# Causal cross-attention followed by a feed-forward layer routed through three trees

A Trainium2 kernel in raw Bass, and a series of changes to it. Each change is traced through the code, then its result is given.

The kernel runs 16 batches of 256 tokens through a software pipeline: each engine executes `step(b, b // 2, b % 2)` for 19 steps, and a step works on several batches at different stages. SP loads inputs, stacks the split query and key parts through DRAM and zeroes the pages of `xs_dram`; PE computes scores, weighted sums and transposes in PSUM; ACT takes exponentials and copies; DVE takes maxima, norms and tree decisions; Pool masks and scatters rows into `xs_dram`. A tail then reads the pages back in quads into `xb`, multiplies them by the leaf weights and gathers the results. Most buffers have two slots picked by `b % 2`, and counting semaphores order the engines: 16 per DMA, 1 per compute instruction that signals. `zeroed[0]` and `zeroed[1]` count the even and odd zeroing batches from 4 on, and `scatter(m, tree)` for m of 1 and above waits for the count that includes batch m + 3.

## The inputs

The reference program's inputs, by name, type and shape:

~~~text
x: float32 [16, 256, 256]
ctx_1024: float32 [16, 256, 256]
L0_xattn_w_q: float32 [256, 256]
L0_xattn_w_k: float32 [256, 256]
L0_xattn_w_v: float32 [256, 256]
L0_xattn_w_o: float32 [256, 256]
L0_ffn_q_node_w: float32 [15, 256]
L0_ffn_q_node_b: float32 [15]
L0_ffn_q_w1: float32 [16, 256, 64]
L0_ffn_q_b1: float32 [16, 64]
L0_ffn_q_w2: float32 [16, 64, 256]
L0_ffn_q_b2: float32 [16, 256]
L0_ffn_k_node_w: float32 [15, 256]
L0_ffn_k_node_b: float32 [15]
L0_ffn_k_w1: float32 [16, 256, 64]
L0_ffn_k_b1: float32 [16, 64]
L0_ffn_k_w2: float32 [16, 64, 256]
L0_ffn_k_b2: float32 [16, 256]
L0_ffn_v_node_w: float32 [15, 256]
L0_ffn_v_node_b: float32 [15]
L0_ffn_v_w1: float32 [16, 256, 64]
L0_ffn_v_b1: float32 [16, 64]
L0_ffn_v_w2: float32 [16, 64, 256]
L0_ffn_v_b2: float32 [16, 256]
~~~

## The kernel

This version passes the check below. Parts that the changes do not touch are left out, as marked.

~~~python
from contextlib import ExitStack
import concourse.bass as bass
import numpy as np
from concourse import mybir
FP, BF, FR, I32 = mybir.dt.float32, mybir.dt.bfloat16, mybir.dt.float32r, mybir.dt.int32
ALU, ACT, AX = mybir.AluOpType, mybir.ActivationFunctionType, mybir.AxisListType
P = 128
NB, S, D = 16, 256, 256
T = S // P
C = D // P
NH = 16
DK = D // NH
HQ = 32 // DK
PARTS = 4
KS = PARTS * DK
KM = KS + 2
TREES, LEAVES, NODES, HID = 3, 16, 15, 64
TL = TREES * LEAVES
RUN = P
NTOK = NB * S
BLOCKS = (NTOK - LEAVES) // RUN + LEAVES
BLOCKS += -BLOCKS % 8
ROWS = BLOCKS * RUN
EPS = 1e-5
NEG = -3.0e38
SC = DK ** -0.5
SC2 = D ** -0.5
PAIRS = NH // 2
STACKS = 4
QP, KP = 3, 2
UNLOADS = 16 * (QP + KP)
LAG = 3
RING = 3
NAL = 25
PIECES = 4
FIRST = 8
U = 4
UP = 4
XB = 8
QB = XB // 2
PAIRB = BLOCKS // 2
QUADB = BLOCKS // 4
W2, B1 = C * HID, C * HID + D
WROW = B1 + 1
def build(nc, x, ctxT, wqT, wkT, wvT, woT, nodeT, nodeb, leafw1, leafw2, out):
    ctx = ExitStack()
    scope = ExitStack()
    with ctx:
        def sb(name, shape, dt=FP, at=ctx):
            return at.enter_context(nc.sbuf_tensor(name, shape, dt))
        def sem(name):
            return ctx.enter_context(nc.semaphore(name))
        def sems(name, n=2):
            return [sem(f"{name}{i}") for i in range(n)]
        xs_dram = [nc.dram_tensor(f"xs_dram{t}", [ROWS, D], FP, kind="Internal").ap() for t in range(TREES)]
        parts_dram = [nc.dram_tensor(f"parts_dram{i}", [2, C, QP, P, S], FP, kind="Internal").ap() for i in range(2)]
        ys_dram = [nc.dram_tensor(f"ys_dram{t}", [ROWS, D], FP, kind="Internal").ap() for t in range(TREES)]
        x1_dram = nc.dram_tensor("x1_dram", [NTOK, D], FP, kind="Internal").ap()
# ... lines 59 to 84 left out
        pairs = [ctx.enter_context(nc.psum_tensor(f"banks{i}", [P, 2, 512], FP)) for i in range(4)]
        banks = [pairs[i // 2][:, i % 2, :] for i in range(8)]
        def at(name, shape, dt=FP):
            return sb(name, shape, dt, scope)
# ... lines 89 to 132 left out
        def carve(n, *shape):
            first = carved[0]
            carved[0] += n
            assert carved[0] <= 2 * LEAVES * WROW
            part = tables[:, first:first + n]
            return part.rearrange("p (t d) -> p t d", t=shape[0]) if shape else part
# ... lines 139 to 178 left out
        def ge(eng, semaphore, value):
            if not isinstance(value, int) or value > 0:
                eng.wait_ge(semaphore, value)
        def apart(eng):
            eng.sem_inc(passed)
        def pipeline(step):
            for b in range(NB + 3):
                step(b, b // 2, b % 2)
        def zero_from(b):
            return 3 * (b + 2) if b <= 4 else 18 + 2 * (b - 4)
        def by_page(ap):
            return ap.rearrange("(s g) d -> s g d", g=BLOCKS)
        def al(m, k):
            return NAL * m + k
        def scattered(eng, tree, m):
            eng.wait_ge(scat[tree][m % RING], 16 * T * (m // RING + 1))
        def st_banks(b, p):
            return S_BANKS if b == NB - 1 and p % 2 == 1 else ST_BANKS
        def has(b, k):
            return 0 <= b + k < NB
        def upto(b, k):
            return min(b + k + 1, NB)
        def ge_edge(eng, semaphore, b, k):
            ge(eng, semaphore, upto(b, k))
        NCONST = 3
        WARM, FILL, FILL_K, FILL_X = 36, 6, 24, 8
        IDLE = 14, 24, 30, 8, 16, 70, 80
        NALC = 11
# ... lines 207 to 209 left out
        def _(sp):
            def load_x(b, s):
                ge(sp, xn_done, T * (b - 1))
                sp.dma_start(xt[s][:], x[bass.ds(b * S, S), :].rearrange("(t p) d -> p t d", p=P)).then_inc(x_in[s], 16)
            def load_c(b, s):
                ge(sp, v_ps, b - 1)
                sp.dma_start(ct[s][:], ctxT[bass.ds(b * D, D), :].rearrange("(c p) k -> p c k", p=P)).then_inc(c_in[s], 16)
            def load_xr(b, s):
                ge(sp, x1_sb, b - 1)
                sp.dma_start(xr[s][:], x[bass.ds(b * S, S), :].rearrange("(t p) d -> p t d", p=P)).then_inc(xr_in[s], 16)
            def unload(b, n, s, m):
                hi, lo, hi_sem, lo_sem = ((q_hi, q_lo, qh_sb, ql_sb), (k_hi, k_lo, kh_sb, kl_sb))[m]
                if m == 0:
                    for r in range(4):
                        ge(sp, stacked[r][s], 16 * STACKS * n)
                sp.wait_ge(hi_sem, b + 1)
                sp.wait_ge(lo_sem, b + 1)
                for r, part in enumerate((hi, lo, hi) if m == 0 else (hi, lo)):
                    sp.dma_start(parts_dram[s][m, :, r].rearrange("c p k -> p c k"), part[s][:].bitcast(FP)).then_inc(unloaded[s], 16)
            def stack(b, s, r, ms=(0, 1)):
                ge(sp, st_ps, PAIRS * (b - 2) + 2 * r + 2)
                c, par = r // HQ, r % HQ
                hs = slice(4 * r, 4 * r + 4)
                for m, full in enumerate((q4, k4)):
                    src = parts_dram[s][m, c].rearrange("r (d e n) k -> e (r d) (n k)", e=HQ, n=4)[par]
                    if m in ms:
                        for x in range(2):
                            first = x * DK if m == 0 else 0
                            sp.dma_start(full[s][2 * DK * x:2 * DK * (x + 1), hs, :].bitcast(FP).rearrange("p h k -> p (h k)"),
                                         src[first:first + 2 * DK, :]).then_inc(stacked[r][s], 16)
            def zero_pages(b):
                k = 3 if b <= 3 else 2
                done = zeroed_first if b <= 3 else zeroed[b % 2]
                for tree in range(TREES):
                    sp.dma_start(by_page(xs_dram[tree])[:, zero_from(b):zero_from(b + 1), :],
                                 zero[:, 0:k * D].rearrange("p (r d) -> p r d", d=D)).then_inc(done, 16)
            def load_table(t, k):
                ls = slice(k * LEAVES // PIECES, (k + 1) * LEAVES // PIECES)
                sp.dma_start(wl[t][:, ls, 0:W2], leafw1[t, :, ls, :]).then_inc(wt_late[t], 16)
                sp.dma_start(wl[t][0:HID + 1, ls, W2:WROW], leafw2[t, :, ls, :]).then_inc(wt_late[t], 16)
                sp.dma_start(wl[t][HID + 1:P, ls, W2:WROW],
                             zero[HID + 1:P, 0:WROW - W2].unsqueeze(1).to_broadcast([P - HID - 1, LEAVES // PIECES, WROW - W2])
                             ).then_inc(wt_late[t], 16)
            def first_weights(k):
                ls = slice(k * LEAVES // FIRST, (k + 1) * LEAVES // FIRST)
                sp.dma_start(wl0[:, ls, 0:W2], leafw1[0, :, ls, :]).then_inc(wt_late[0], 16)
                if k == 0:
                    sp.wait_ge(w_pad, 1)
                sp.dma_start(wl0[0:HID + 1, ls, W2:WROW], leafw2[0, :, ls, :]).then_inc(wt_late[0], 16)
            def step(b, n, u):
                if b == NB - 1:
                    sp.wait_ge(ml_sb, b + 1)
                    sp.wait_ge(st_ps, PAIRS * (b - 1))
                    sp.dma_start(q4[u][KS + 1:KS + 2, :, :].bitcast(FP), m_lo[:].bitcast(FP)).then_inc(m_row, 16)
                if has(b, 3):
                    load_x(b + 3, 1 - u)
                if has(b, 1):
                    stack(b + 1, 1 - u, 2)
                if has(b, 1):
                    stack(b + 1, 1 - u, 3)
                if has(b, 2):
                    unload(b + 2, n + 1, u, 0)
                if b < NB:
                    zero_pages(b)
                if b == NB - 1:
                    sp.wait_ge(zeroed[0], 16 * TREES * (b // 2 - 1))
                    zero_pages(b + 1)
                if has(b, -1):
                    load_xr(b - 1, 1 - u)
                if has(b, -2):
                    ge(sp, x1_sb, b - 1)
                    sp.dma_start(x1_dram[bass.ds((b - 2) * S, S), :].rearrange("(t p) d -> p t d", p=P),
                                 x1[u][:]).then_inc(x1_out[u], 16)
                if has(b, 2):
                    sp.wait_ge(unloaded[u], UNLOADS * (n + 1) + 16 * QP)
                    unload(b + 2, n + 1, u, 1)
                    stack(b + 2, u, 0, ms=(0,))
                    sp.wait_ge(unloaded[u], UNLOADS * (n + 2))
                    stack(b + 2, u, 0, ms=(1,))
                if has(b, 3):
                    load_c(b + 3, 1 - u)
                if has(b, 2):
                    stack(b + 2, u, 1)
                if 0 <= b - 4 < FIRST:
                    first_weights(b - 4)
                if b == NB - 1:
                    sp.wait_ge(xn_done, T * NB)
                    sp.wait_ge(v_ps, NB)
                    for k in range(PIECES):
                        load_table(1, k)
                    for later in (b + 2, b + 3):
                        sp.wait_ge(zeroed[later % 2], 16 * TREES * (later // 2 - 2))
                        zero_pages(later)
                if b in (NB, NB + 1):
                    sp.wait_ge(st_ps, PAIRS * (NB - 1))
                    half = PIECES // 2
                    for k in range((b - NB) * half, (b - NB + 1) * half):
                        load_table(2, k)
            def ramp():
                for b in range(2):
                    load_x(b, b)
                    load_c(b, b)
                unload(0, 0, 0, 1)
                load_x(2, 0)
                sp.wait_ge(unloaded[0], 16 * KP)
                for r in range(4):
                    stack(0, 0, r, ms=(1,))
                unload(0, 0, 0, 0)
                sp.wait_ge(unloaded[0], UNLOADS)
                for r in range(2):
                    stack(0, 0, r, ms=(0,))
                unload(1, 0, 1, 1)
                for r in range(2, 4):
                    stack(0, 0, r, ms=(0,))
                sp.wait_ge(unloaded[1], 16 * KP)
                unload(1, 0, 1, 0)
                for r in range(2):
                    stack(1, 1, r, ms=(1,))
                load_c(2, 0)
# ... lines 329 to 332 left out
                for b in (-2, -1):
                    zero_pages(b)
            ramp()
            pipeline(step)
            for s in range(2):
                sp.wait_ge(x1_out[s], 16 * (NB // 2))
            def quad_rows(ap, q):
                return by_page(ap)[:, 4 * q:4 * q + 4, :]
            def load_quad(q):
                ge(sp, xbT_ps, 2 * (q - QB + 1))
                rows = quad_rows(xs_dram[q // QUADB], q % QUADB)
                if q == 0:
                    sp.dma_start(xb[0][:, 0:2, :], rows[:, 0:2, :]).then_inc(xb_first, 16)
                    sp.dma_start(xb[0][:, 2:4, :], rows[:, 2:4, :]).then_inc(xb_in[0], 16)
                else:
                    sp.dma_start(xb[q % QB][:], rows).then_inc(xb_in[q % QB], 16)
            def store_quad(q):
                sp.wait_ge(y_sb, 2 * (q + 1))
                sp.dma_start(quad_rows(ys_dram[q // QUADB], q % QUADB), yb[q % QB][:]).then_inc(y_out[q % QB], 16)
            sp.wait_ge(zeroed[0], 16 * TREES * 8)
            sp.wait_ge(zeroed[1], 16 * TREES * 7)
            for m in range(NB - RING, NB):
                scattered(sp, 0, m)
# ... lines 356 to 365 left out
            def rows(ap, b):
                return ap[bass.ds(b * S, S), :].rearrange("(t p) d -> p t d", p=P)
            def load_x1r(i, u):
                b = i * U + u
                ge(sp, res_sb, T * (b - U + 1))
                sp.dma_start(x1r[u][:], rows(x1_dram, b)).then_inc(x1r_in[u], 16)
            def store_final(i, u):
                b = i * U + u
                sp.wait_ge(res_sb, T * (b + 1))
                sp.dma_start(rows(out, b), res[u][:]).then_inc(r_out[u], 16)
# ... lines 376 to 387 left out
        def _(pe):
# ... lines 389 to 406 left out
            def scores_T(b, u, p):
# ... lines 408 to 413 left out
                elif p >= 2:
                    pe.wait_ge(exp_sb, PAIRS * b + p - 1)
                for e in range(2):
                    t, ps, q, k = 2 * p + e, st_banks(b, p)[:, e, :], q4[u], k4[u]
# ... lines 418 to 423 left out
                if b == NB - 1:
                    pe.wait_ge(maskT_ok, 2)
                    for e in range(2):
                        ps = st_banks(b, p)[:, e, :]
                        mm(ps[:, 0:P], identb[:], maskT[:], start=False, stop=False)
                        last = mm(ps[:, S:S + P], identb[:], maskT[:], start=False, stop=True)
                last.then_inc(st_ps, 1)
            def weigh(b, u, r):
                c, par = r // HQ, r % HQ
                pe.wait_ge(sel_sb if b < NB - 1 else exp_sb, PAIRS * b + 2 * r + 2)
                if r == 0:
                    pe.wait_ge(v_sb, b + 1)
                if r < HQ:
                    ge(pe, *((a_sb, HQ * (b - 1) + 1) if par == 0 else (aT_sb, b)))
                for kt in range(T):
                    for g in range(4):
                        t = 4 * r + g
                        last = mm(W_BANKS[par][32 * g:32 * g + 32, c * S + kt * P:c * S + S],
                                  vp[u][:, kt, t, :],
                                  pt[:, t, 0:S] if kt == 0 else pt[:, t, S:S + P],
                                  start=(kt == 0), stop=(kt == 1))
                last.then_inc(pv_ps, 1)
            def rows_of(b, par):
                pe.wait_ge(nd_sb, HQ * (b - 1) + par + 1)
                for t in range(T):
                    for c in range(C):
                        last = nc.tensor.transpose(W_BANKS[par][:, (t * C + c) * P:(t * C + c) * P + P],
                                                   nd[par][:, c * S + t * P:c * S + t * P + P], ident[:])
                last.then_inc(ndT_ps, 1)
            def rank(b, u):
                pe.wait_ge(oh_sb, b - 2)
                ge(pe, ml_sb, upto(b, 0))
                o = oh[1 - u]
                mm(G6[:, 128:128 + TL], trib[:], o[:, 0:TL], start=True, stop=True)
                mm(G6[:, 192:192 + TL], trib[:], o[:, TL:2 * TL], start=True, stop=False)
                mm(G6[:, 192:192 + TL], onesb[:], o[:, 0:TL], start=False, stop=True)
                mm(G6[:, 256:256 + TL], onesb[:], o[:, 0:TL], start=True, stop=False)
                mm(G6[:, 256:256 + TL], onesb[:], o[:, TL:2 * TL], start=False, stop=True
                   ).then_inc(rank_ps, 1)
            def maxima_T(b, u):
                pe.wait_ge(max_sb, PAIRS * (b + 1))
                ge(pe, xnT_sb, upto(b, 2))
                ge_edge(pe, sc_sb, b, -3)
                for t in range(T):
                    last = nc.tensor.transpose(G6[0:NH, t * P:t * P + P], mneg[u][:, t, :], ident[:])
                last.then_inc(mT_ps, 1)
            def warm(n):
                for _ in range(n):
                    mm(S_BANKS[:, 0, 0:P], onesb[:], onesb[:], start=True, stop=True)
            def step(b, n, u):
                for j in range(PAIRS):
                    if has(b, 1):
                        scores(b, n, u, j)
                    if j == 0 and b == NB - 1:
                        maxima_T(b, u)
                    if j >= LAG and has(b, 0):
                        scores_T(b, u, j - LAG)
                    if j < LAG and has(b, -1):
                        scores_T(b - 1, 1 - u, j + PAIRS - LAG)
                    if j == 6 and has(b, 0):
                        weigh(b, u, 0)
                    if j == 0 and b >= NB:
                        rank(b, u)
                        if b > NB:
                            warm(IDLE[2 if b == NB + 1 else 5])
                    if j in (0, 2, 4) and has(b, -1) and not (j == 0 and b == NB - 1):
                        weigh(b - 1, 1 - u, j // 2 + 1)
                    if j == 0 and has(b, 0) and b < NB - 1:
                        maxima_T(b, u)
                    if j == 0 and b == NB - 1:
                        weigh(b - 1, 1 - u, 1)
                    if j == 1 and has(b, 2):
                        pe.wait_ge(xnT_sb, b + 3)
                        ge(pe, x1_sb, upto(b, -2))
                        ge_edge(pe, v_sb, b, 0)
                        ge_edge(pe, kl_sb, b, 1)
                        project(G7, wq, lambda c: xnT[:, c * S:c * S + S]).then_inc(q_ps, 1)
                    if j == 2 and has(b, -3) and b < NB:
                        rank(b, u)
                    if j == 3 and has(b, 2):
                        pe.wait_ge(c_in[u], 16 * (n + 2))
                        pe.wait_ge(qh_sb, b + 3)
                        pe.wait_ge(ql_sb, b + 3)
                        project(G7, wk, lambda c: ct[u][:, c, :]).then_inc(k_ps, 1)
                    if j == 3 and has(b, -1):
                        rows_of(b, 0)
                    if j == 4 and has(b, -2):
                        pe.wait_ge(xn2_sb, T * (b - 1))
                        if has(b, -3):
                            pe.wait_ge(alloc, al(b - 3, 3))
                        ge_edge(pe, ml_sb, b, 0)
                        for t in range(T):
                            for c in range(C):
                                last = nc.tensor.transpose(G6[:, c * S + t * P:c * S + t * P + P],
                                                           xn2s[(b - 2) % RING][:, t, c * P:c * P + P], ident[:])
                        last.then_inc(xn2T_ps, 1)
                        if b == NB + 1:
                            warm(IDLE[3])
                    if j == 5 and has(b, 1):
                        pe.wait_ge(c_in[1 - u], 16 * (n + 1 + u))
                        pe.wait_ge(kh_sb, upto(b, 2))
                        pe.wait_ge(kl_sb, upto(b, 2))
                        ge_edge(pe, x1_sb, b, -2)
                        for t in range(T):
                            for c in range(C):
                                last = mm(G7[:, t * D:t * D + D], ct[1 - u][:, c, t * P:t * P + P], wv[:, c, :],
                                          start=(c == 0), stop=(c == C - 1))
                        last.then_inc(v_ps, 1)
                    if j == 5 and has(b, -1):
                        rows_of(b, 1)
                        if b == NB:
                            warm(IDLE[0])
                    if j == 6 and has(b, -1):
                        pe.wait_ge(a_sb, HQ * b)
                        for t in range(T):
                            for c in range(C):
                                last = nc.tensor.transpose(W_BANKS[1][:, c * S + t * P:c * S + t * P + P],
                                                           arow[:, t, c * P:c * P + P], ident[:])
                        last.then_inc(aT_ps, 1)
                    if j == 6 and has(b, -2):
                        pe.wait_ge(xn2T_sb, b - 1)
                        for t in range(T):
                            for c in range(C):
                                last = mm(G6[:, t * 64:t * 64 + TREES * NODES], xn2T[:, c * S + t * P:c * S + t * P + P],
                                          ndT[:, c, :], start=(c == 0), stop=(c == C - 1))
                        last.then_inc(node_ps, 1)
                        if b == NB + 1:
                            warm(IDLE[4])
                    if j == 7 and has(b, -1):
                        pe.wait_ge(aT_sb, b)
                        pe.wait_ge(v_sb, upto(b, 1))
                        ge_edge(pe, x1_sb, b, -2)
                        for t in range(T):
                            for c in range(C):
# ... lines 558 to 560 left out
                        if b == NB:
                            warm(IDLE[1])
                    if j == 7 and has(b, 3):
                        pe.wait_ge(xn_done, T * (b + 4))
                        ge(pe, sc_sb, upto(b, -2))
                        ge_edge(pe, ml_sb, b, 0)
                        ge_edge(pe, xnT_sb, b, 2)
                        for t in range(T):
                            for c in range(C):
                                last = nc.tensor.transpose(G6[:, c * S + t * P:c * S + t * P + P],
                                                           xn[1 - u][:, t, c * P:c * P + P], ident[:])
                        last.then_inc(xnT_ps, 1)
            def first_scores(j):
# ... lines 574 to 584 left out
            def transpose_in(b):
                pe.wait_ge(xn_done, T * (b + 1))
                ge(pe, xnT_sb, b)
                for t in range(T):
                    for c in range(C):
                        last = nc.tensor.transpose(G6[:, c * S + t * P:c * S + t * P + P],
                                                   xn[b % 2][:, t, c * P:c * P + P], ident[:])
                last.then_inc(xnT_ps, 1)
            def ramp():
                pe.wait_ge(ones_ok, 1)
                warm(WARM)
                pe.wait_ge(c_in[0], 16)
                pe.wait_ge(wk_in, 16)
                project(W_BANKS[0], wk, lambda c: ct[0][:, c, :]).then_inc(k_ps, 1)
                warm(FILL_K)
                pe.wait_ge(ident_ok, 3)
                transpose_in(0)
                warm(FILL_X)
                pe.wait_ge(xnT_sb, 1)
                pe.wait_ge(wq_in, 16)
                project(G7, wq, lambda c: xnT[:, c * S:c * S + S]).then_inc(q_ps, 1)
                pe.wait_ge(c_in[1], 16)
                project(W_BANKS[1], wk, lambda c: ct[1][:, c, :]).then_inc(k_ps, 1)
                transpose_in(1)
                warm(FILL)
                pe.wait_ge(xnT_sb, 2)
                pe.wait_ge(qh_sb, 1)
                pe.wait_ge(ql_sb, 1)
                project(G7, wq, lambda c: xnT[:, c * S:c * S + S]).then_inc(q_ps, 1)
                warm(FILL)
                pe.wait_ge(weights, 16 * 5)
                pe.wait_ge(qh_sb, 2)
                pe.wait_ge(ql_sb, 2)
                for t in range(T):
                    for c in range(C):
                        last = mm(G7[:, t * D:t * D + D], ct[0][:, c, t * P:t * P + P], wv[:, c, :],
                                  start=(c == 0), stop=(c == C - 1))
                last.then_inc(v_ps, 1)
                pe.wait_ge(mask_ok, 3)
                for j in range(PAIRS):
                    first_scores(j)
                    if j == 5:
                        transpose_in(2)
            ramp()
            pe.wait_ge(consts, NCONST)
            pipeline(step)
            pe.wait_ge(leafdiag_sb, TREES)
            pe.wait_ge(x1_sb, NB)
            mm(G7[:, 0:TREES * BLOCKS], onesb[:], leafdiag[:].rearrange("p r b -> p (r b)"),
               start=True, stop=True).then_inc(leaf_ps, 1)
            warm(IDLE[6])
            G = TREES * PAIRB
            def block_T(i, u):
                g = i * XB + u
                if isinstance(i, int) and g == 0:
                    pe.wait_ge(xb_first, 16)
                elif isinstance(i, int) and g == 1:
                    pe.wait_ge(xb_in[0], 16)
                elif u % 2 == 0:
                    pe.wait_ge(xb_in[u // 2], 16 * (i + 1))
                ge(pe, xbT_sb, g - 1)
                for c in range(C):
                    for e in range(2):
                        at0 = (c * 2 + e) * P
                        last = nc.tensor.transpose(banks[u % 2][:, at0:at0 + P], xb[u // 2][:, u % 2 * 2 + e, c * P:c * P + P], ident[:])
                last.then_inc(xbT_ps, 1)
            def block_h(i, u):
                g = i * XB + u
                pe.wait_ge(xbT_sb, g + 1)
                pe.wait_ge(w_cp, 2 * (g + 1))
                ge(pe, h_sb, 2 * (g - 1))
                for c in range(C):
                    for e in range(2):
                        last = mm(banks[2 + u % 2][e * HID:(e + 1) * HID, 0:P], wb[u % UP][:, e, c * HID:c * HID + HID],
                                  xbT[u % 2][:, c, e, :], start=(c == 0), stop=(c == C - 1))
                last.then_inc(h_ps, 1)
            def block_out(i, u):
                g = i * XB + u
                pe.wait_ge(h_sb, 2 * (g + 1))
                ge(pe, y_sb, g - 1)
                for e in range(2):
                    last = mm(banks[4 + u % 2][:, e * D:e * D + D], hT[u % 2][e][:], wb[u % UP][:, e, W2:W2 + D],
                              start=True, stop=True)
                last.then_inc(y_ps, 1)
            def blocks(i, more):
                for u in range(XB):
# ... lines 671 to 684 left out
            def transposes(i, u):
# ... lines 686 to 689 left out
                for ps, src, done, free in ((banks[0], q_all, tq_ps, qT_sb), (banks[1], k_all, tk_ps, kT_sb)):
                    ge(pe, free, b)
                    for t in range(T):
                        for c in range(C):
                            last = nc.tensor.transpose(ps[:, c * S + t * P:c * S + t * P + P],
                                                       src[:, b, t * D + c * P:t * D + c * P + P], ident[:])
                    last.then_inc(done, 1)
# ... lines 697 to 741 left out
        def _(act):
            def exps(b, p):
                act.wait_ge(st_ps, PAIRS * b + p + 1)
                if p % 2 == 0:
                    ge(act, pv_ps, 4 * (b - 1) + p // 2 + 1)
                nc.scalar.activation(pt[:, 2 * p:2 * p + 2, :], st_banks(b, p)[:, :, 0:S + P], ACT.Exp,
                                     scale=SC).then_inc(exp_sb, 1)
            def weighed(b, par):
                act.wait_ge(pv_ps, 4 * (b - 1) + 3 + par)
                ge(act, ndT_ps, HQ * (b - 2) + par + 1)
                nc.scalar.copy(nd[par][:], W_BANKS[par][:]).then_inc(nd_sb, 1)
            def step(b, n, u):
                for j in range(PAIRS):
                    if j == 0 and has(b, 2):
                        act.wait_ge(xnT_ps, b + 3)
                        ge(act, q_ps, b + 2)
                        nc.scalar.copy(xnT[:], G6[:]).then_inc(xnT_sb, 1)
                    if j == 2 and has(b, 2):
                        act.wait_ge(q_ps, b + 3)
                        ge(act, unloaded[u], UNLOADS * (n + 1))
                        nc.scalar.copy(q_hi[u][:].rearrange("p c k -> p (c k)"), G7[:]).then_inc(qh_sb, 1)
                    if j == 3 and has(b, -1):
                        weighed(b, 0)
                    if j == 7 and has(b, -1):
                        act.wait_ge(aT_ps, b)
                        ge(act, wo_ps, b - 1)
                        nc.scalar.copy(aT[:], W_BANKS[1][:]).then_inc(aT_sb, 1)
                    if j == 4 and has(b, 2):
                        act.wait_ge(k_ps, b + 3)
                        nc.scalar.copy(k_hi[u][:].rearrange("p c k -> p (c k)"), G7[:]).then_inc(kh_sb, 1)
                    if j == 5 and has(b, -1):
                        weighed(b, 1)
                    if j == 5 and has(b, -2):
                        act.wait_ge(xn2T_ps, b - 1)
                        ge(act, node_ps, b - 2)
                        nc.scalar.copy(xn2T[:], G6[:]).then_inc(xn2T_sb, 1)
                    if j == 6 and has(b, 1):
                        act.wait_ge(v_ps, b + 2)
                        ge(act, pv_ps, 4 * b)
                        nc.scalar.copy(vp[1 - u][:].rearrange("p t h c -> p (t h) c")[:, :, 0:DK],
                                       G7[:].rearrange("p (m c) -> p m c", c=DK)).then_inc(v_sb, 1)
                    if j >= LAG and has(b, 0):
                        exps(b, j - LAG)
                    if j < LAG and has(b, -1) and not (j == 1 and b == NB - 1):
                        exps(b - 1, j + PAIRS - LAG)
                    if j == 1 and has(b, 0):
                        act.wait_ge(mh_sb, b + 1)
                        ge(act, st_ps, PAIRS * (b - 1))
                        if b < NB - 1:
                            act.wait_ge(ml_sb, b + 1)
                        act.dma_start(q4[u][KS:KS + 1, :, :].bitcast(FP), m_hi[:].bitcast(FP)).then_inc(m_row, 16)
                        if b < NB - 1:
                            act.dma_start(q4[u][KS + 1:KS + 2, :, :].bitcast(FP), m_lo[:].bitcast(FP)).then_inc(m_row, 16)
                        else:
                            exps(b - 1, j + PAIRS - LAG)
# ... lines 797 to 801 left out
            def high(part, ps, ready, count, done):
                act.wait_ge(ready, count)
                nc.scalar.copy(part[:].rearrange("p c k -> p (c k)"), ps[:]).then_inc(done, 1)
            def ramp():
                high(k_hi[0], W_BANKS[0], k_ps, 1, kh_sb)
                act.wait_ge(xnT_ps, 1)
                nc.scalar.copy(xnT[:], G6[:]).then_inc(xnT_sb, 1)
                high(q_hi[0], G7, q_ps, 1, qh_sb)
                high(k_hi[1], W_BANKS[1], k_ps, 2, kh_sb)
                act.wait_ge(xnT_ps, 2)
                nc.scalar.copy(xnT[:], G6[:]).then_inc(xnT_sb, 1)
                high(q_hi[1], G7, q_ps, 2, qh_sb)
                act.wait_ge(vp_ones, 2)
                act.wait_ge(v_ps, 1)
                nc.scalar.copy(vp[0][:].rearrange("p t h c -> p (t h) c")[:, :, 0:DK],
                               G7[:].rearrange("p (m c) -> p m c", c=DK)).then_inc(v_sb, 1)
# ... lines 818 to 820 left out
            def copy_xT(i, u):
                g = i * XB + u
                act.wait_ge(xbT_ps, g + 1)
                ge(act, h_ps, g - 1)
                nc.scalar.copy(xbT[u % 2][:].rearrange("p c e k -> p (c e k)"), banks[u % 2][:]).then_inc(xbT_sb, 1)
# ... lines 826 to 853 left out
            def copy_qT(i, u):
                b = i * U + u
                act.wait_ge(tq_ps, b + 1)
                ge(act, s2_ps, b - 1)
                nc.scalar.copy(qT[u % 2][:], banks[0][:]).then_inc(qT_sb, 1)
# ... lines 859 to 880 left out
        def _(v):
# ... lines 882 to 890 left out
            def norm_out(b, s):
                v.wait_ge(rstd1, b + 1)
                ge(v, xnT_ps, b - 1)
                for t in range(T):
                    nc.vector.tensor_scalar(xn[s][:, t, :], xt[s][:, t, :], mv1[:, t, 0:1], rs1[:, t:t + 1],
                                            ALU.subtract, ALU.mult).then_inc(xn_done, 1)
            def divide(b, par):
                v.wait_ge(ndT_ps, HQ * (b - 1) + par + 1)
# ... lines 899 to 907 left out
            def low_part(b, u, hi, lo, hi_sem, lo_sem):
                v.wait_ge(hi_sem, b + 3)
                nc.vector.tensor_tensor(lo[u][:].rearrange("p c k -> p (c k)"), G7[:],
                                        hi[u][:].bitcast(FP).rearrange("p c k -> p (c k)"),
                                        ALU.subtract).then_inc(lo_sem, 1)
# ... lines 913 to 919 left out
            def max_rows(b):
                v.wait_ge(mT_ps, b + 1)
                ge(v, m_row, 32 * b)
                nc.vector.tensor_copy(m_hi[:], G6[0:NH, 0:S]).then_inc(mh_sb, 1)
                v.wait_ge(mh_sb, b + 1)
                nc.vector.tensor_tensor(m_lo[:], G6[0:NH, 0:S], m_hi[:].bitcast(FP), ALU.subtract).then_inc(ml_sb, 1)
            def residual_stats(b, u):
                v.wait_ge(x1_sb, b - 1)
# ... lines 928 to 934 left out
            def step(b, n, u):
                for j in range(PAIRS):
                    if j == 0 and b == NB - 1:
                        max_rows(b)
                    if j == 0 and has(b, -2):
                        residual(b, n, u)
                    if j == 6 and has(b, -1):
                        divide(b, 1)
                    if j == 7 and has(b, -2):
                        tree(b, n, u)
                    if has(b, 1):
                        v.wait_ge(s_ps, PAIRS * (b + 1) + j + 1)
                        if j == 0:
                            ge(v, mT_ps, b)
                        for t, cols in ((1, slice(0, S)), (0, slice(S, S + P))):
                            last = nc.vector.tensor_reduce(mneg[1 - u][:, t, 2 * j:2 * j + 2], S_BANKS[:, :, cols],
                                                           axis=AX.X, op=ALU.max, negate=True)
                        last.then_inc(max_sb, 1)
                    if j == 0 and has(b, -2):
                        residual_stats(b, u)
                    if j == 0 and has(b, 0) and b < NB - 1:
                        max_rows(b)
                    if j == 0 and b >= NB:
                        for part in (3, 4):
                            allocate(b - 3, part)
                    if j == 2 and has(b, 2):
                        low_part(b, u, q_hi, q_lo, qh_sb, ql_sb)
                    if j == 2 and has(b, -2):
                        v.wait_ge(rstd2, b - 1)
                        ge(v, xn2T_ps, b - 3)
                        if b - 2 >= RING:
                            for r in range(TREES):
                                scattered(v, r, b - 2 - RING)
                        for t in range(T):
                            nc.vector.tensor_scalar(xn2s[(b - 2) % RING][:, t, :], x1[u][:, t, :], mv2[:, t, 0:1],
                                                    rs2[:, t:t + 1], ALU.subtract, ALU.mult).then_inc(xn2_sb, 1)
                    if j >= 3 and has(b, -3) and b < NB:
                        allocate(b - 3, j)
                    if j == 2 and b >= NB:
                        for part in (5, 6):
                            allocate(b - 3, part)
                    if j == 3 and has(b, 3):
                        norm_in(b + 3, n + 1 + u, 1 - u)
                    if j == 4 and has(b, 2):
                        low_part(b, u, k_hi, k_lo, kh_sb, kl_sb)
                    if j == 4 and has(b, -1):
                        divide(b, 0)
                    if j == 5 and has(b, 3):
                        norm_out(b + 3, 1 - u)
            def tree(b, n, u):
                v.wait_ge(node_ps, b - 1)
                nc.vector.tensor_tensor(sc[:], G6[:, 0:128].rearrange("p (t m) -> p t m", t=T)[:, :, 0:TREES * NODES],
                                        ndb[:], ALU.add).then_inc(sc_sb, 1)
                v.wait_ge(sc_sb, b - 1)
                scr = sc[:].rearrange("p t (r m) -> p (t r) m", m=NODES)
                nc.vector.tensor_scalar(g2[:, :, :, 1], scr, 0.0, None, ALU.is_ge).then_inc(g_step, 1)
                nc.vector.tensor_scalar(g2[:, :, :, 0], scr, 0.0, None, ALU.is_lt).then_inc(g_step, 1)
                v.wait_ge(g_step, 2 * (b - 1))
                R = T * TREES
# ... lines 994 to 1007 left out
            def allocate(m, j):
                s = m % 2
                tt, ts, stt = nc.vector.tensor_tensor, nc.vector.tensor_scalar, nc.vector.scalar_tensor_tensor
                def by_half(tile):
                    return tile[:].unsqueeze(1).to_broadcast([P, T, TL])
                if j == 3:
# ... lines 1014 to 1017 left out
                    tt(rk[:], G6[:, 128:256].rearrange("p (t m) -> p t m", t=T)[:, :, 0:TL], by_half(cnt[s]),
                       ALU.add).then_inc(alloc, 1)
                    stt(cnt_i[:], G6[:, 256:256 + TL], float(RUN - 1), cnt[s][:], ALU.add, ALU.add).then_inc(alloc, 1)
                    tt(cnt[1 - s][:], G6[:, 256:256 + TL], cnt[s][:], ALU.add).then_inc(alloc, 1)
                if j == 4:
                    v.wait_ge(alloc, al(m, 2))
# ... lines 1024 to 1070 left out
            def low(hi, lo, ps, hi_sem, count, lo_sem):
                v.wait_ge(hi_sem, count)
                nc.vector.tensor_tensor(lo[:].rearrange("p c k -> p (c k)"), ps[:],
                                        hi[:].bitcast(FP).rearrange("p c k -> p (c k)"), ALU.subtract).then_inc(lo_sem, 1)
            def first_maxima(j):
                v.wait_ge(s_ps, j + 1)
                two = ST_BANKS if j % 2 else S_BANKS
                for t, cols in ((1, slice(0, S)), (0, slice(S, S + P))):
                    last = nc.vector.tensor_reduce(mneg[0][:, t, 2 * j:2 * j + 2], two[:, :, cols],
                                                   axis=AX.X, op=ALU.max, negate=True)
                last.then_inc(max_sb, 1)
            def ramp():
                norm_in(0, 0, 0)
# ... lines 1084 to 1125 left out
            K = PAIRB // XB
            for tree in range(TREES):
                v.wait_ge(wt_late[tree], 32 * FIRST if tree == 0 else 48 * PIECES)
                for u in range(XB):
                    take_weights(tree, tree * K, u)
# ... lines 1131 to 1133 left out
            def copy_kT(i, u):
                b = i * U + u
                v.wait_ge(tk_ps, b + 1)
                ge(v, s2_ps, b - 1)
                nc.vector.tensor_copy(kT[u % 2][:], banks[1][:]).then_inc(kT_sb, 1)
# ... lines 1139 to 1178 left out
        def _(gp):
            pool = nc.gpsimd
            pool.memset(ident[:], 0.0).then_inc(ident_ok, 1)
            pool.memset(onesb[:], 1.0).then_inc(ones_ok, 1)
            pool.memset(mhalf[:], -0.5).then_inc(ident_ok, 1)
# ... lines 1184 to 1191 left out
            gp.wait_ge(ident_ok, 3)
            pool.tensor_copy(identb[:], ident[:]).then_inc(mask_ok, 1)
            def late_consts():
                for tile, value in ((cnt[0], 0.0), (pages[0], 0), (ends[0], 0.0), (shift[0], 0.0), (owner, 0.0), (smask, 1.0)):
# ... lines 1196 to 1217 left out
            def select(b, p):
                gp.wait_ge(exp_sb, PAIRS * b + p + 1)
                apart(gp)
                for cols in (slice(0, P), slice(S, S + P)):
# ... lines 1222 to 1225 left out
            def scatter(m, tree):
                if m == 0:
                    gp.wait_ge(zeroed_first, 16 * TREES * 6)
                else:
                    gp.wait_ge(zeroed[(m + 3) % 2], 16 * TREES * ((m + 1) // 2))
                gp.wait_ge(alloc, al(m, NAL))
                for t in range(T):
# ... lines 1233 to 1235 left out
            def step(b, n, u):
                for j in range(PAIRS):
                    if j in (0, 2, 4) and has(b, -4) and b < NB - 1:
                        scatter(b - 4, j // 2)
                    if j == 1 and has(b, -2):
                        rsqrt(b - 2, aggr2, mv2, ve2, var2, rs2, rstd2, (xn2_sb, T * (b - 2)))
                    if j == 2 and b >= NB:
                        for tree in range(TREES):
                            scatter(b - 3, tree)
                    if j == 4 and has(b, 3):
                        rsqrt(b + 3, aggr1, mv1, ve1, var1, rs1, rstd1, (xn_done, T * (b + 3)))
                    if j >= LAG and has(b, 0) and b < NB - 1:
                        select(b, j - LAG)
                    if j < LAG and has(b, -1) and b < NB:
                        select(b - 1, j + PAIRS - LAG)
                    if j == 6 and b == NB - 1:
                        for m in (b - 4, b - 3):
                            for tree in range(TREES):
                                scatter(m, tree)
# ... lines 1255 to 1299 left out
def kernel(**a):
# ... lines 1301 to 1310 left out
    def by_dim(w):
        return w.reshape(D, C, NH // C, DK).transpose(0, 1, 3, 2).reshape(D, D)
# ... lines 1313 to 1322 left out
    args = {k: nc.dram_tensor(k, v.shape, mybir.dt.from_np(v.dtype), kind="ExternalInput").ap()
            for k, v in arrays.items()}
    out = nc.dram_tensor("out", (NTOK, D), FP, kind="ExternalOutput").ap()
# ... lines 1326 to 1329 left out
~~~

## The check

Each version is built for the chip and then run in the instruction-level simulator with its race detector on. The run must end, and the outputs must be finite and agree with the reference within bounds. A version can fail by a data race (a PSUM bank conflict among them), a semaphore race, a deadlock, NaN or inf, wrong values, a read of memory that it has not written, or a refusal by the build. The simulator fills memory that was never written with NaN and refuses most reads of bytes that still belong to an earlier tile.

## Change 1, to the kernel above

~~~diff
--- before.py
+++ after.py
@@ -258,6 +258,15 @@
                 sp.dma_start(wl0[0:HID + 1, ls, W2:WROW], leafw2[0, :, ls, :]).then_inc(wt_late[0], 16)
             def step(b, n, u):
                 if b == NB - 1:
+                    sp.wait_ge(xn_done, T * NB)
+                    sp.wait_ge(v_ps, NB)
+                    for k in range(PIECES):
+                        load_table(1, k)
+                if b == NB:
+                    sp.wait_ge(st_ps, PAIRS * (NB - 1))
+                    for k in range(PIECES):
+                        load_table(2, k)
+                if b == NB - 1:
                     sp.wait_ge(ml_sb, b + 1)
                     sp.wait_ge(st_ps, PAIRS * (b - 1))
                     sp.dma_start(q4[u][KS + 1:KS + 2, :, :].bitcast(FP), m_lo[:].bitcast(FP)).then_inc(m_row, 16)
@@ -269,11 +278,7 @@
                     stack(b + 1, 1 - u, 3)
                 if has(b, 2):
                     unload(b + 2, n + 1, u, 0)
-                if b < NB:
-                    zero_pages(b)
-                if b == NB - 1:
-                    sp.wait_ge(zeroed[0], 16 * TREES * (b // 2 - 1))
-                    zero_pages(b + 1)
+                zero_pages(b)
                 if has(b, -1):
                     load_xr(b - 1, 1 - u)
                 if has(b, -2):
~~~

The change adds load_table calls for wl[1] at the top of SP's step NB - 1 and for wl[2] in step NB, and runs zero_pages(b) in every step. Two things are to be checked: whether every zero_pages write to an xs_dram page lands before any scatter into it, and whether all writes to wl[1] and wl[2] have landed once wt_late reaches 48 * PIECES.

Each `zero_pages` call adds 3 x 16 = 48. When SP reaches the kept loop `for later in (b + 2, b + 3):` in step 15, `zeroed[0]` has been given batches 4, 6, ..., 14, that is 6 x 48 = 288, because batch 16 now belongs to step 16. For `later` = 18 the kept wait asks for 48 x (9 - 2) = 336. The missing 48 come from `zero_pages(16)`, behind this wait on SP itself, so SP would hang there.

An earlier line of that step breaks first. The added block issues `load_table(1, k)` for four pieces and the kept block issues the same four again; its waits, `xn_done` at 32 and `v_ps` at 16, were already met. Nothing waits on `wt_late[1]` between. DMAs on one queue are pipelined and a later one may write before an earlier one has, so the two passes write `wl[1]` unordered, a data race.

Both carry equal bytes, but each pass adds 4 x 3 x 16 = 192. `48 * PIECES` is 192, which a mixture of the passes can reach with part of the table missing.

Verdict: it fails with a data race.

Result: the version failed with a data race.

~~~text
RaceCondition: Single-core race (core 0)
WRITE(tables) without proper synchronization with prior op WRITE(tables) that updates wt_late1 to 16, but this WRITE only waited on wt_late1 >= 0. Both are SDMA packets (numbered per (queue, engine) ring, over the whole run, in the order their producers registered them): prior is packets on HWDGE queue of SP (qSPDynamicHW) engines 0,1,2,3,4,5,6,7,8,9,10,11,12,13,14,15 (#462 on engine 0); current is packets on HWDGE queue of SP (qSPDynamicHW) engines 0,1,2,3,4,5,6,7,8,9,10,11,12,13,14,15 (#480 on engine 0): same ring (engine 0), but no packet from #462 up to (not including) #480 carries DMB or  [cut]
[cut]
~~~

## Change 2, to the kernel above

~~~diff
--- before.py
+++ after.py
@@ -484,12 +484,15 @@
                         weigh(b, u, 0)
                     if j == 0 and b >= NB:
                         rank(b, u)
-                        if b > NB:
-                            warm(IDLE[2 if b == NB + 1 else 5])
                     if j in (0, 2, 4) and has(b, -1) and not (j == 0 and b == NB - 1):
                         weigh(b - 1, 1 - u, j // 2 + 1)
-                    if j == 0 and has(b, 0) and b < NB - 1:
-                        maxima_T(b, u)
+                    if j == 0 and has(b, 0):
+                        pe.wait_ge(max_sb, PAIRS * (b + 1))
+                        ge(pe, xnT_sb, upto(b, 2))
+                        ge_edge(pe, sc_sb, b, -3)
+                        for t in range(T):
+                            last = nc.tensor.transpose(G6[0:NH, t * P:t * P + P], mneg[u][:, t, :], ident[:])
+                        last.then_inc(mT_ps, 1)
                     if j == 0 and b == NB - 1:
                         weigh(b - 1, 1 - u, 1)
                     if j == 1 and has(b, 2):
@@ -517,8 +520,6 @@
                                 last = nc.tensor.transpose(G6[:, c * S + t * P:c * S + t * P + P],
                                                            xn2s[(b - 2) % RING][:, t, c * P:c * P + P], ident[:])
                         last.then_inc(xn2T_ps, 1)
-                        if b == NB + 1:
-                            warm(IDLE[3])
                     if j == 5 and has(b, 1):
                         pe.wait_ge(c_in[1 - u], 16 * (n + 1 + u))
                         pe.wait_ge(kh_sb, upto(b, 2))
~~~

The change drops two warm calls from the tensor engine's step and writes the body of maxima_T inline at j == 0 for every b that has(b, 0) admits. Two things are to be checked: whether every transpose of mneg into G6 is ordered against max_rows reading G6 in step NB - 1, and whether no later instruction depends on what the dropped warm calls wrote to S_BANKS.

In step 15 the kept line `if j == 0 and b == NB - 1:` calls `maxima_T(b, u)`, whose last transpose raises `mT_ps` to 16. The new block is not limited by `b < NB - 1`, so at the same j it transposes `mneg[u]` into `G6[0:NH, ...]` again. Its waits, `max_sb` at 128, `xnT_sb` at 16 and `sc_sb` at 13, were passed by the first call.

On DVE, `max_rows(15)` waits for `mT_ps` at 16, which the first call alone supplies, and reads `G6[0:NH, 0:S]` twice, raising `mh_sb` and `ml_sb`. The second block waits for neither, so PE writes partitions 0 to 15 of that bank unordered against DVE's reads. The values rewritten are the same, but the Trainium skill's page "PSUM — Partial Sum Buffer" states that two engines on one bank and quadrant at once collide and that colliding reads return wrong data.

The dropped `warm` calls fall in steps NB + 1 and NB + 2, after the last `scores_T` in step NB. `warm` raises no semaphore, so no count depends on it.

Verdict: it fails with a data race.

Result: the version failed with a data race.

~~~text
PsumBankConflict: PSUM bank conflict (core 0): DVE READ(banks3) and the earlier PE WRITE(banks3) both use PSUM bank 6, partitions 0-31, and nothing orders them: the earlier instruction is PE instruction #2454 and engine DVE is only synchronized with PE instructions through #2448. Two engines may not access one 2048-byte PSUM bank within the same 32-partition quadrant at the same time, reads included and whether or not their bytes overlap (here partitions 0-15 on PE and 0-15 on DVE): the bank is one single-ported RAM per partition and the hardware does not arbitrate. On trn2 the NEFF runs to completion and NRT reports TRAINIUM_NC_ERROR_TYPE_PSUM_COLLISION (NRT_EXEC_COMPLETED_WITH_ERR, code 1004), a colliding read can return corrupted data and a colliding Activation or DVE write is mostly dropped; measured for every pairing of a PE write, an Activation read or write and a DVE read or write in one block, clean across quadrants and across banks. Order the two with a semaphore wait, or put them on different banks. (neuron-cc's scheduler fences such pairs, in a pass concourse does not run; Tile serializes the accesses to each PSUM bank.)
[cut]
~~~

## Change 3, to the kernel above

~~~diff
--- before.py
+++ after.py
@@ -298,7 +298,6 @@
                     for k in range(PIECES):
                         load_table(1, k)
                     for later in (b + 2, b + 3):
-                        sp.wait_ge(zeroed[later % 2], 16 * TREES * (later // 2 - 2))
                         zero_pages(later)
                 if b in (NB, NB + 1):
                     sp.wait_ge(st_ps, PAIRS * (NB - 1))
~~~

The change removes SP's wait on zeroed[later % 2] before the last two zero_pages calls in step NB - 1. Two things are to be checked: whether scatter's wait on zeroed[1] for m = NB - 4 can be met only by the batches it counts, and whether the same holds of zeroed[0] for m = NB - 3, with zero_pages(NB + 2) issued unwaited.

Each `zero_pages` call issues three DMAs of 16 increments. `zero_pages(15)` in step 15 takes `zeroed[1]` from 240 to 288. Pool's `scatter(12, tree)`, at j == 6 of its step 15, waits for 16 x 3 x 6 = 288, which is meant to prove that batch, pages 40 and 41. SP goes on to `zero_pages(17)` on the same semaphore, and the waits it passes between are on `zeroed[0]`, `x1_sb`, `xn_done` and `v_ps`.

The Trainium skill's page "DMA: Bandwidth & Descriptors" says that 16 engines finish independently and that two DMAs in flight on one semaphore can fill each other's count. With one engine behind on batch 15, the others bring 240 + 15 x 3 = 285, and three increments of batch 17 make 288. The scatter then starts while that engine's zeros are still to land on its pages: a semaphore race.

On `zeroed[0]`, `scatter(13, tree)` waits for 336, and batch 18 now adds to it with no wait for 336 on SP, so that count alone no longer names batch 16. That wait stands in Pool's step 16, behind the one on `zeroed[1]`.

Verdict: it fails with a semaphore race.

Result: the version failed with a semaphore race.

~~~text
SemaphoreRace: SP (I-819) increments semaphore 120:zeroed1 from 288 to 304 and is not ordered after Pool (I-12384)'s wait for it >= 288, which can be met by SP (I-794) (incremented it to 256), SP (I-795) (incremented it to 272), SP (I-796) (incremented it to 288) and also by SP (I-795) (incremented it to 272), SP (I-796) (incremented it to 288) and this update: on hardware the wait may pass after either.
~~~

## Change 4, to the kernel above

~~~diff
--- before.py
+++ after.py
@@ -272,7 +272,6 @@
                 if b < NB:
                     zero_pages(b)
                 if b == NB - 1:
-                    sp.wait_ge(zeroed[0], 16 * TREES * (b // 2 - 1))
                     zero_pages(b + 1)
                 if has(b, -1):
                     load_xr(b - 1, 1 - u)
@@ -298,7 +297,6 @@
                     for k in range(PIECES):
                         load_table(1, k)
                     for later in (b + 2, b + 3):
-                        sp.wait_ge(zeroed[later % 2], 16 * TREES * (later // 2 - 2))
                         zero_pages(later)
                 if b in (NB, NB + 1):
                     sp.wait_ge(st_ps, PAIRS * (NB - 1))
~~~

The change removes SP's waits on zeroed before zero_pages(NB) and before the last two zero_pages calls, all in step NB - 1. Two things are to be checked: whether earlier batches on zeroed[0] are known complete when zero_pages(NB) adds to it, and whether each count that scatter awaits on zeroed[0] or zeroed[1] proves that the pages it writes are zeroed.

`zero_pages(14)` takes `zeroed[0]` from 240 to 288 in step 14, and `zero_pages(16)` follows in step 15. The waits SP passes between them are on `x1_sb`, `ml_sb` and `st_ps`. SP therefore no longer establishes 288 itself before adding batch 16; the odd semaphore settles the version without that question.

`scatter(m, tree)` awaits `16 * TREES * ((m + 1) // 2)` on `zeroed[(m + 3) % 2]`, to prove batch m + 3. For m = 14 and 15 the counts, 336 and 384, are the totals of seven and eight batches, so only complete batches meet them. For m = 12 the count is 288 on `zeroed[1]`, where batch 15 adds the last 48 and batch 17 takes the semaphore on to 336.

SP issues batch 17 in the same step as batch 15 with no wait on `zeroed[1]` between. The 16 engines of a DMA post their increments independently, so 15 of them can bring 240 to 285 and supply the last 3 from batch 17. Pool's `scatter(12, tree)` then passes 288 with one engine's zeros for pages 40 and 41 outstanding, a semaphore race.

Verdict: it fails with a semaphore race.

Result: the version failed with a semaphore race.

~~~text
SemaphoreRace: SP (I-818) increments semaphore 120:zeroed1 from 288 to 304 and is not ordered after Pool (I-12383)'s wait for it >= 288, which can be met by SP (I-794) (incremented it to 256), SP (I-795) (incremented it to 272), SP (I-796) (incremented it to 288) and also by SP (I-795) (incremented it to 272), SP (I-796) (incremented it to 288) and this update: on hardware the wait may pass after either.
~~~

## Change 5, to the kernel above

~~~diff
--- before.py
+++ after.py
@@ -632,15 +632,10 @@
             pe.wait_ge(x1_sb, NB)
             mm(G7[:, 0:TREES * BLOCKS], onesb[:], leafdiag[:].rearrange("p r b -> p (r b)"),
                start=True, stop=True).then_inc(leaf_ps, 1)
-            warm(IDLE[6])
             G = TREES * PAIRB
             def block_T(i, u):
                 g = i * XB + u
-                if isinstance(i, int) and g == 0:
-                    pe.wait_ge(xb_first, 16)
-                elif isinstance(i, int) and g == 1:
-                    pe.wait_ge(xb_in[0], 16)
-                elif u % 2 == 0:
+                if u % 2 == 0:
                     pe.wait_ge(xb_in[u // 2], 16 * (i + 1))
                 ge(pe, xbT_sb, g - 1)
                 for c in range(C):
~~~

The change removes warm(IDLE[6]) and block_T's separate waits for its first two blocks, so that every even u waits on xb_in[u // 2] alone. Two things are to be checked: whether xb[0][:, 0:2, :], whose load signals xb_first, has landed when the first block_T reads it, and whether semaphores order the first block_T writes to banks[0] and banks[1] after all earlier reads of them.

For quad 0, `load_quad` issues two DMAs from SP: `xb[0][:, 0:2, :]`, raising `xb_first`, then `xb[0][:, 2:4, :]`, raising `xb_in[0]` by 16. Block 0 reads slices 0 and 1 after `xb_in[0]` reaches 16. Only the second DMA can supply that, because quad 4, next on that semaphore, waits for `xbT_ps` at 2. Both DMAs have 128 rows outermost, so both use all 16 engines. The Trainium skill's page "DMA: Bandwidth & Descriptors" states that an increment lands only after every earlier write of its engine. Sixteen increments of the second DMA therefore prove every share of the first, and block 1 reads slices 2 and 3 behind the same wait.

`warm(IDLE[6])` holds no wait and no increment, so removing it takes no order from PE. `S_BANKS` and `ST_BANKS` are read by DVE's reduces and ACT's `exps`: `maxima_T` for batch 15 waited for `max_sb` at 8 x 16 = 128, and `weigh` for batch 15 with r = 3 waited for `exp_sb` at 120 + 8 = 128. ACT's copies out of `W_BANKS` are covered by `nd_sb` at 32 and `aT_sb` at 16, and DVE's `divide` of the rows that `rows_of` puts there by `a_sb` at 32. The first `block_T` follows all of these on PE.

Verdict: it passes the check.

Result: the version passed the check.
